# A change to a kernel

A Trainium2 kernel in raw Bass. Each change is traced through the code before it is run; then its result is given, and at the end why.

## The inputs

From the reference program:

~~~python
kernel_name = 'mk_xattn_ffn_d4_seqx_r8_4e3e4b'
~~~

The reference program's inputs, by name, type and shape:

~~~text
x: float32 [8, 128, 128]
ctx_1024: float32 [8, 120, 128]
fside_1x1xSxS2_0: float32 [1, 1, 128, 120]
mask_BxS2_if1: int32 [8, 120]
mask_BxS2_ik0: int32 [8, 120]
mask_BxSxS2_bk0: bool [8, 128, 120]
L0_xattn_Wk: float32 [128, 128]
L0_xattn_Wv: float32 [128, 128]
L0_xattn_bv: float32 [128]
L0_xattn_Wq: float32 [128, 128]
L0_xattn_bq: float32 [128]
L0_xattn_Wo: float32 [128, 128]
L0_xattn_bo: float32 [128]
L0_ffn_q_w: float32 [1024, 128]
L0_ffn_k_w: float32 [1024, 128]
L0_ffn_v_w: float32 [64, 128, 128]
L0_ffn_o_w: float32 [64, 128, 128]
L0_ffn_sel_v_w: float32 [64, 128]
L0_ffn_sel_o_w: float32 [64, 128]
L0_ffn_route_scale: float32 [1]
L1_xattn_W_Q: float32 [128, 128]
L1_xattn_b_Q: float32 [128]
L1_xattn_W_K: float32 [128, 128]
L1_xattn_b_K: float32 [128]
L1_xattn_W_V: float32 [128, 128]
L1_xattn_b_V: float32 [128]
L1_xattn_W_O: float32 [128, 128]
L1_xattn_b_O: float32 [128]
L1_ffn_W_fc: float32 [512, 128]
L1_ffn_ln_w: float32 [512]
L1_ffn_ln_b: float32 [512]
L1_ffn_W_proj: float32 [128, 512]
L2_xattn_Wq: float32 [128, 128]
L2_xattn_Wkv: float32 [128, 256]
L2_xattn_Wo: float32 [128, 128]
L2_xattn_qn_w: float32 [2, 64]
L2_xattn_kn_w: float32 [2, 64]
L2_ffn_Wg: float32 [128, 8]
L2_ffn_W1: float32 [8, 128, 256]
L2_ffn_b1: float32 [8, 256]
L2_ffn_W2: float32 [8, 256, 128]
L2_ffn_b2: float32 [8, 128]
L3_xattn_Wq: float32 [1024, 128]
L3_xattn_Wk: float32 [1024, 128]
L3_xattn_Wv: float32 [1024, 128]
L3_xattn_Wp: float32 [128, 1024]
L3_ffn_gate: float32 [8, 128]
L3_ffn_corr_bias: float32 [8]
L3_ffn_w1: float32 [8, 64, 64]
L3_ffn_w2: float32 [8, 64, 64]
L3_ffn_fc1_w: float32 [64, 128]
L3_ffn_fc2_w: float32 [128, 64]
L3_ffn_up_w: float32 [512, 128]
L3_ffn_down_w: float32 [128, 512]
~~~

## The kernel

This version passes the check below. Parts that the changes do not touch are left out, as marked.

~~~python
from contextlib import ExitStack
import concourse.bass as bass
from concourse import mybir
F32 = mybir.dt.float32
ALU = mybir.AluOpType
ACT = mybir.ActivationFunctionType
AX = mybir.AxisListType
B, S, K, D = 8, 128, 120, 128
E = 8
LANES = (0, 1)
PAIRS = B // 2
L0X, L0F, L1X, L1F, L2X, L2F, L3X, L3F = range(8)
# ... lines 13 to 15 left out
GONE = -1e30
W_SLOTS, G_SLOTS = 4, 6
# ... lines 18 to 28 left out
}
RAW = {
    "raw0x": [("wk", D), ("wq", D), ("wv", D), ("wo", D), ("bq", D), ("bv", D), ("bo", D)],
    "raw0f": [("q", H0F * D), ("k", H0F * D)],
# ... lines 33 to 63 stand in the diff
def build(nc, x_in, ctx_in, q_mask, k_mask, pair_mask, packs, experts, gates_of, out):
    with ExitStack() as stack:
        def sb(name, shape, dt=F32):
            return stack.enter_context(nc.sbuf_tensor(name, shape, dt))
        def sem(name):
            return stack.enter_context(nc.semaphore(name))
        class Step:
            def __init__(self, name, per_layer):
                self.sems = [sem(f"{name}_{lane}") for lane in LANES]
# ... lines 73 to 75 left out
            def upto(self, layer, n, pair):
                assert 1 <= n <= self.per_layer[layer]
                earlier = sum(count for of, count in self.per_layer.items() if of < layer)
                return sum(self.per_layer.values()) * pair + earlier + n
# ... lines 80 to 90 left out
            def upto(self, layer, n, pair):
                return self.per_pair * pair + self.counts[layer][n - 1]
        part, loaded = {}, {}
        for pack, members in PACKS.items():
            t = sb(f"w_{pack}", [128, width(members)])
            at = 0
            for name, n in members:
                part[pack, name] = t[:, at:at + n]
                at += n
            part[pack] = t
# ... lines 101 to 119 stand in the diff
        qk = sb("qk", [128, H0F * D])
        proj_rows = sb("proj_rows", [128, D])
        values2 = sb("values2", [128, 2 * D])
        qkn = sb("qkn", [128, 1])
        lens = sb("lens", [128, 2 * B])
        pm = sb("pm", [128, B * K], mybir.dt.uint8)
        x_next = sb("x_next", [128, 2 * D])
        ctx_front = sb("ctx_front", [128, 2 * K])
        ctx_back = sb("ctx_back", [128, 2 * K])
        x_out = sb("x_out", [128, B * D])
        weights = [sb(f"weights{i}", [128, E * D]) for i in range(W_SLOTS)]
# ... lines 131 to 148 left out
        f_route = sb("f_route", [128, 5, 256])
        f_group = sb("f_group", [128, 6, 32])
        f_gate = sb("f_gate", [128, 256])
        f_gateT = [sb(f"f_gateT{t}", [128, S]) for t in range(2)]
        f_bank = [stack.enter_context(nc.psum_tensor(f"f_bank{lane}", [128, 512], F32)) for lane in LANES]
# ... lines 154 to 170 left out
        route = sb("route", [128, 7, 16])
# ... lines 172 to 179 left out
        bank = [[stack.enter_context(nc.psum_tensor(f"bank{lane}{i}", [128, 512], F32)) for i in range(3)]
                for lane in LANES]
        raw0x = wide_a[0]
        raw0f = wide_b[0]
        raw2x = wide_a[1]
        raw_lens = wide_b[1][:, 0:2 * B * K].bitcast(mybir.dt.int32)
# ... lines 186 to 195 left out
        f_kv_ready, f_xT_ready, f_probs_ready, f_pT_ready, f_logits_ready, f_q_ready, f_v_ready, f_mixT_ready = (
            Stage(f_taken, what) for what in ("kv", "xT", "probs", "pT", "logits", "q", "v", "mixT"))
        f_computed = Course("f_computed", [
            ("var", L0X), ("xn", L0X), ("max", L0X), ("x", L0X), ("var", L0F), ("xn", L0F), ("max", L0F), ("max", L0F),
            ("x", L0F), ("var", L1X), ("mid", L1X)])
        f_var_ready, f_xn_ready, f_max_ready, f_x_ready, f_mid_ready = (
# ... lines 202 to 209 stand in the diff
        f_gates_stored = [sem(f"f_gates_stored{t}") for t in range(2)]
        f_spread_loaded = [sem(f"f_spread_loaded{i}") for i in range(G_SLOTS)]
        f_weights_loaded = [sem(f"f_weights_loaded{i}") for i in range(W_SLOTS)]
        f_gated_ready = sem("f_gated_ready")
        f_expert_psum = sem("f_expert_psum")
        x_loaded = sem("x_loaded")
        ctx_front_loaded = sem("ctx_front_loaded")
        ctx_back_loaded = [sem(f"ctx_back_loaded{lane}") for lane in LANES]
        def each(n, *extra):
            return {layer: n for layer in BACK} | dict(extra)
# ... lines 220 to 257 left out
        dve_chain = sem("dve_chain")
        pool_chain = sem("pool_chain")
        def columns(t, lane, n):
            return t[:, n * lane:n * lane + n]
        def raw(t, pack, name):
            at = 0
            for member, n in RAW[pack]:
# ... lines 265 to 322 stand in the diff
                next(streams[stream])
            for steps in streams.values():
                for _ in steps:
                    pass
        with nc.Block() as block:
            @block.sync
            def _(sp):
# ... lines 330 to 345 left out
                def front_pair(pair):
# ... lines 347 to 350 left out
                    for n in range(TILES):
# ... lines 352 to 355 left out
                        if n == 2 * W_SLOTS and pair + 1 < PAIRS:
                            for lane in LANES:
                                sp.wait_ge(f_x_bias_ready[lane], f_x_bias_ready.upto(L0X, 1, pair))
                                sp.wait_ge(f_scores_psum[lane], f_scores_psum.upto(L0X, 1, pair))
                            cols = slice(2 * D * (pair + 1), 2 * D * (pair + 2))
                            sp.dma_start(x_next[:, :], x_in[:, cols]).then_inc(x_loaded, 16)
                            cols = slice(2 * K * (pair + 1), 2 * K * (pair + 2))
                            sp.dma_start(ctx_front[:, :], ctx_in[:, cols]).then_inc(ctx_front_loaded, 16)
# ... lines 364 to 370 stand in the diff
                    if pair + 1 < PAIRS:
                        sp.wait_ge(kv_psum[lane], kv_psum.upto(L2X, 3, pair))
                        cols = slice(K * (2 * pair + 2 + lane), K * (2 * pair + 3 + lane))
                        sp.dma_start(columns(ctx_back, lane, K), ctx_in[:, cols]).then_inc(ctx_back_loaded[lane], 16)
                        yield
                    sp.wait_ge(x_ready[lane], x_ready.upto(L3F, 1, pair))
                    cols = slice(D * (2 * pair + lane), D * (2 * pair + lane + 1))
                    sp.dma_start(out[:, cols], x_out[:, cols]).then_inc(out_stored, 16)
                    yield
                def back_steps(lane):
                    for pair in range(PAIRS):
                        yield from back_lane(pair, lane)
                weave("SP", front_steps(), back_steps(0), back_steps(1))
            @block.tensor
# ... lines 385 to 396 stand in the diff
                        mm(f_bank[lane][:, 0:K], l0_key, columns(ctx_front, lane, K))
# ... lines 398 to 403 stand in the diff
                        nc.tensor.transpose(f_bank[lane][:, 0:S], f_xn[lane][:, :], ident).then_inc(f_xT_psum[lane], 1)
                        yield
# ... lines 406 to 411 left out
                    for lane in LANES:
                        pe.wait_ge(f_probs_ready[lane], f_probs_ready.upto(L0X, 1, pair))
                        nc.tensor.transpose(f_bank[lane][0:K, 0:S], f_b[lane][:, 0:K], ident).then_inc(f_pT_psum[lane], 1)
                        yield
                    for lane in LANES:
                        pe.wait_ge(f_pT_ready[lane], f_pT_ready.upto(L0X, 1, pair))
                        mm(f_bank[lane][:, 0:D], f_a[lane][0:K, 0:S], f_kv[lane][0:K, K:K + D])\
                            .then_inc(f_out_psum[lane], 1)
# ... lines 420 to 426 stand in the diff
                        yield
                    for lane in LANES:
                        pe.wait_ge(f_xT_ready[lane], f_xT_ready.upto(L0F, 1, pair))
                        mm(f_bank[lane][:, 0:128], f_xnT[lane][:, :], part["L0f", "sel"]).then_inc(f_logits_psum[lane], 1)
# ... lines 431 to 436 stand in the diff
                                pe.wait_ge(f_q_ready[lane], f_q_ready.upto(L0F, 1, pair))
                            for c in range(4):
                                at = 512 * half + 128 * c
# ... lines 440 to 470 stand in the diff
                                h = 4 * half + c
                                last = nc.tensor.transpose(f_bank[lane][:, 128 * c:128 * c + 128],
                                                           f_b[lane][:, 128 * h:128 * h + 128], ident)
                            last.then_inc(f_pT_psum[lane], 1)
                            yield
                    pe.wait_ge(f_pT_ready[0], f_pT_ready.upto(L0F, 2, pair))
                    turn_gates(1)
                    yield
                    def expert_products(n, to, first, last):
# ... lines 480 to 486 left out
                        for e in range(E):
                            ins = mm(to, gated[n % G_SLOTS][:, S * e:S * e + S],
# ... lines 489 to 512 left out
                    for h in range(H0F):
                        for lane in LANES:
                            if h == 0:
                                pe.wait_ge(f_mixT_ready[lane], f_mixT_ready.upto(L0F, 2, pair))
# ... lines 517 to 525 stand in the diff
                    pe.wait_ge(loaded["raw2x"], 16)
                    for h in range(H2X):
                        r = slice(64 * h, 64 * h + 64)
                        last = mm(bank[h][1][:, 0:D], raw(raw2x, "raw2x", "wv")[r, :], raw(raw2x, "raw2x", "wo")[r, :])
                        last.then_inc(setup_products, 1)
                    yield
                    pe.wait_ge(setup_computed, TERNARY)
# ... lines 533 to 537 left out
                    pe.wait_ge(setup_computed, PROJ_SCALED)
# ... lines 539 to 541 left out
                    last.then_inc(setup_products, 1)
                    yield
                def back_lane(pair, lane):
# ... lines 545 to 551 stand in the diff
                            pe.wait_ge(f_mid_ready[lane], f_mid_ready.upto(L1X, 1, pair))
                        else:
                            pe.wait_ge(xn_ready[lane], xn_ready.upto(layer, 1, pair))
                        nc.tensor.transpose(bank[lane][0][:, 0:S], rows[:, :], ident).then_inc(xnT_psum[lane], 1)
# ... lines 556 to 815 left out
                weave("PE", front_steps(), back_steps(0), back_steps(1))
            @block.scalar
            def _(act):
                def copy(o, i, bias=0.0, scale=1.0):
                    return nc.scalar.activation(o, i, ACT.Identity, bias=bias, scale=scale)
                def front_pair(pair):
# ... lines 822 to 843 left out
                    for lane in LANES:
                        act.wait_ge(f_logits_psum[lane], f_logits_psum.upto(L0F, 1, pair))
                        mine = f_route[:, 0, :].rearrange("p (t n c) -> p n t c", t=2, n=2)[:, lane]
                        copy(mine, f_bank[lane][:, 0:128].rearrange("p (t c) -> p t c", t=2))\
                            .then_inc(f_logits_ready[lane], 1)
                        yield
                    for half in range(2):
                        for lane in LANES:
                            act.wait_ge(f_q_psum[lane], f_q_psum.upto(L0F, half + 1, pair))
# ... lines 853 to 861 stand in the diff
                            act.wait_ge(f_max_ready[lane], f_max_ready.upto(L0F, half + 1, pair))
                            for c in range(4):
                                h = 4 * half + c
                                last = nc.scalar.activation(f_b[lane][:, 128 * h:128 * h + 128],
                                                            f_bank[lane][:, 128 * c:128 * c + 128], ACT.Exp,
                                                            bias=f_max_neg[lane][:, h:h + 1],
# ... lines 868 to 878 stand in the diff
                            copy(f_a[lane][:, 512 * half:512 * half + 512], f_bank[lane][:, :])\
                                .then_inc(f_pT_ready[lane], 1)
# ... lines 881 to 889 left out
                    for half in range(2):
                        for lane in LANES:
                            act.wait_ge(f_mix_psum[lane], f_mix_psum.upto(L0F, half + 1, pair))
# ... lines 893 to 902 stand in the diff
                        yield
                    act.wait_ge(setup_products, PROJ_BIAS)
                    copy(proj_rows[:, :], bank[1][0][:, 0:D]).then_inc(setup_taken, 1)
                    yield
                    act.wait_ge(setup_products, PROJ_TOTAL)
                    copy(proj_scratch[:, 0:D], bank[0][0][:, 0:D], scale=-1.0 / 512).then_inc(setup_taken, 1)
                    yield
                def back_lane(pair, lane):
# ... lines 911 to 1020 left out
                    nc.scalar.activation(route[:, 1, E * lane:E * lane + E], bank[lane][2][:, 0:E], ACT.Exp,
                                         scale=-1.0).then_inc(gate_exp[lane], 1)
# ... lines 1023 to 1043 left out
                weave("Activation", front_steps(), back_steps(0), back_steps(1))
            @block.gpsimd
            def _(pool):
                chain = [0]
                def link(ins):
                    chain[0] += 1
                    ins.then_inc(pool_chain, 1)
                    pool.wait_ge(pool_chain, chain[0])
                def front_pair(pair):
                    def inverse_root(lane, layer):
                        pool.wait_ge(f_var_ready[lane], f_var_ready.upto(layer, 1, pair))
# ... lines 1055 to 1062 stand in the diff
                    yield
                    for lane in LANES:
                        inverse_root(lane, L0F)
                        yield
                    if pair == 0:
                        pool.wait_ge(loaded["L1x"], 16)
# ... lines 1069 to 1075 left out
                        nc.gpsimd.tensor_tensor(x_mid_bias[pair % 2][lane][:, :], f_x[lane][:, :], part["L1x", "bo"], ALU.add)\
# ... lines 1077 to 1109 left out
                    link(nc.gpsimd.tensor_scalar(mask1[lane][:, :], part["const", "iota_k"], k_len, MASKED,
                                                 ALU.is_ge, ALU.mult))
                    nc.gpsimd.tensor_tensor(mask1[lane][:, :], mask1[lane][:, :], part["const", "causal"], ALU.add)\
# ... lines 1113 to 1124 left out
                    nc.gpsimd.tensor_scalar(row_ok[lane][:, 1:2], part["const", "iota_q"], q_len,
                                            row_ok[lane][:, 0:1], ALU.is_lt, ALU.mult).then_inc(masks_ready[lane], 1)
# ... lines 1127 to 1160 left out
                weave("Pool", front_steps(), back_steps(0), back_steps(1))
            @block.vector
            def _(dve):
                chain = [0]
                def link(ins):
                    chain[0] += 1
                    ins.then_inc(dve_chain, 1)
                    dve.wait_ge(dve_chain, chain[0])
                def ts(o, i, s1, s2, op0, op1=None):
                    if op1 is None:
                        return nc.vector.tensor_scalar(o, i, s1, None, op0)
                    return nc.vector.tensor_scalar(o, i, s1, s2, op0, op1)
                def tt(o, a, c, op):
                    return nc.vector.tensor_tensor(o, a, c, op)
                def stt(o, a, scalar, c, op0, op1):
                    return nc.vector.scalar_tensor_tensor(o, a, scalar, c, op0, op1)
                def front_pair(pair):
# ... lines 1178 to 1182 left out
                    def norm_apply(lane, layer, to, rows):
                        dve.wait_ge(f_rstd_ready[lane], f_rstd_ready.upto(layer, 1, pair))
                        return ts(to, rows, f_mean_var[lane][:, 0:1], f_rstd[lane][:, :], ALU.subtract, ALU.mult)
                    def x_done(lane, layer, ins):
# ... lines 1187 to 1200 stand in the diff
                                                negate=True).then_inc(f_max_ready[lane], 1)
                        yield
                    for lane in LANES:
                        dve.wait_ge(f_probs_ready[lane], f_probs_ready.upto(L0X, 1, pair))
                        link(nc.vector.reciprocal(f_row_inv[lane][:, 0:1], f_row_sum[lane][:, 0:1]))
                        yield
                    for lane in LANES:
                        dve.wait_ge(f_x_bias_ready[lane], f_x_bias_ready.upto(L0X, 1, pair))
                        dve.wait_ge(f_out_psum[lane], f_out_psum.upto(L0X, 1, pair))
                        x_done(lane, L0X, stt(f_x[lane][:, :], f_bank[lane][:, 0:D], f_row_inv[lane][:, 0:1],
                                              f_x_bias[lane][:, :], ALU.mult, ALU.add))
                        yield
# ... lines 1213 to 1269 stand in the diff
                        g_out = f_gate[:, 128 + 64 * lane:192 + 64 * lane].rearrange("p (h e) -> p h e", e=E)
                        last = tt(g_out, g_out, f_row_inv[lane][:, :].unsqueeze(2).broadcast_to([128, H0F, E]), ALU.mult)
                        if lane == 0:
                            link(last)
                    last.then_inc(f_gates_ready[1], 1)
# ... lines 1275 to 1306 left out
                        last = nc.vector.tensor_reduce(abs_sum[:, i:i + 1], part["L1f", name], AX.X, ALU.add,
                                                       apply_absolute_value=True)
# ... lines 1309 to 1347 left out
                def back_lane(pair, lane):
# ... lines 1349 to 1367 left out
                    first = part["const", "first"]
# ... lines 1369 to 1576 left out
                weave("DVE", front_steps(), back_steps(0), back_steps(1))
# ... lines 1578 to 1638 left out
~~~

## The check

Each version is built for the chip and then run in the instruction-level simulator with its race detector on. The run must end, and the outputs must be finite and agree with the reference within bounds. A version can fail by a data race, a semaphore race, a deadlock, NaN or inf, wrong values, a read of memory that it has not written, or a refusal by the build. The simulator fills memory that was never written with NaN and refuses most reads of bytes that still belong to an earlier tile.

## Change 1, to the kernel above

~~~diff
--- before.py
+++ after.py
@@ -33,31 +33,32 @@
     "raw2x": [("wv", D), ("wo", D)],
 }
 ORDER = {
-    "PE": "ffffff00fff0f0ffffffffffffffffffffffffffffffffffffffffffffffffffffff001010ff00ff1ff0ff100f00ff1ff01f"
-          "ffff00f1f01f1ff0ff0f1010111010ffffffffff01f0f1f0f0000f0000ff1f01000ff0f1f001f0f01f01f01f111011000101"
-          "01ff1f01011f1fffff11f10fff0f1ff0ff101ffffff10ff110ff110ff010fff0ff10f101010101f11f11f1f11ff1f111ff11"
-          "ff1f1ff101f00f101fff0f10f1111011f110fff10f1110010f1f001f1101010f1f1110f11000f101fff00f011ffff1ffff10"
-          "0ff1ff0ff1ffff101ff0001fff1ff0f1101100100f0f0ff001f00f0100f01f0001ff001f1f0f01f10f0f1ff0110111101000"
-          "000100fff1f01000110f1f00f01f01f01101f10f0001f00111f11f0f0ff1f101001010010010100110100011001101011010"
-          "1100110000101001011111011010001011010010110101101000011011110011",
-    "Activation": "fffff00fff0f0ffffffffffffffffffffffffffff0011000ff00ff0ff01010f01ff01f1ff01fffff001f1ff1ff0ff0f10101"
-          "11010ff01100000f00ff1f0100f00f100001000101111010100001101111111ff11f0ff0f1ff101f0fff0ff100ff11f01ff1"
-          "010fff0ff0ff10f01011011111111111f111f111110f100f10fff0f10111111010111100111100011110111101100100000f"
-          "f100ff1ffff1001ff01ff11ff1fffff0110fff010ff01ff0f111101000000001000100f01f00100110010f0f1ff011111000"
-          "00010ff101001001000100111001011110000010111110101010001000101011010101010011001101011010110101001000"
-          "111110101001001000011011001101111100000011111101",
-    "DVE": "fff0ff0f0fff0f0fffffffffffffffffffffffffffffffffffffffffffffffff0ff01000f000ff0ff11fff11f01101fff1ff"
-          "fffffff0f00f0001100f1ff0ff0ff1f1ffff10f0f1ff000000000000ff1f001f0000f0f10f1fff11f01101f1110f00011000"
-          "10101010f01f1f11111fffff10fffff0fff0f1001f0f0f0f0ff1f1ff1f1ff1f111111f0011011f1111f1f1ffff00f01f1ff1"
-          "1f1f1f1ff110101010f1f0f1101f11f1ff11101f101ff11001101100f1f10ff00f0010101111f11111110001000f0ffff10f"
-          "ffff1f1fff11111f0f1f0ffffffffff0000f000001010110f01ff00f0000f0ff01ff1f00ff000f101f0f01f1001100f11f01"
-          "f01f1f00100110101010f01000f0010000101f01f11f1f1ff00110f000000f01010101f11110111ff1f0f100000100111011"
-          "1100000101001101010101100100100001100101011101011111100000010101111110010010000010101010111101111",
-    "Pool": "ffffff0000ff000110011ff10011110001101110010000101111fffff10000ff100000001111011111011111100101111110"
-          "00f0ffff11011ff11101111110000000001000010010100001011101ffff0000110101010011110000110110110101000011"
+    "PE": "fff0fffffff0fffff0fffff0f0ff0fffffffffffffffffffffffffffffffffffffffff010f0ffff1ffff01ff0ffff0ff11ff"
+          "10011fff11f1f0ff1f01010100ff0f1ff1ff101ff01f1fff1010f1f10111f0ff111f1ff1f010f110ff0101f01f11f00101f0"
+          "101ff10f00010ff01f01f01f10101ff0ff10ffff00f0fff1fff00f1f0010f01f1ff01f110ffff01101001f00f1ff11f1ff10"
+          "10ff001f01ff1f101f11f01010110fff1f110f1f1f0f01ff1f110f01001000f01f01f1f01000f10ff010ff0101f010f1fff1"
+          "f0f0ff001ffff0f1f0fff00f000f10f010f01f0f00f0f10f10011011f1f001f00ff010fff01f0f10f0000f000f101ff0f001"
+          "01ff0f1f01f101001101011f0f100111f1f1ff1f1101f10f1f111f1f10ff0f11010110110011101101010101100100001110"
+          "0101001011011011010000100001100001110100100101011001101100011010111",
+    "Activation": "ffffffff0ff0fffffffffffffffff0ff00fff0fffff00ffff1fff0f010ff0f0ff1f1fff01111fff10f1f1f0ff1ff0f110100"
+          "100111f011f111001f0101ff1f111f0f10101111011101010110101100001011000001f010f0ff1fff0f10ff0f0f0f01f1ff"
+          "f10101fff10f1ff10f0ff11ff100001011001101110f01f001101110f0111f0f1f011ff01011111101110000001111000101"
+          "00000100f0f01ff1ff0ff10010f0ffff0ffff01010ff10f01000f0f0f0ff011f00f01f101101101010000f10f10000010011"
+          "0f0f100ff01f000101001f010110101011011111111111110110101010111110110101000101101011000010111001010010"
+          "1011101000000110001010100001100011011110101001100111011",
+    "DVE": "fffffffffff0ffffff0fffffff0fffff0ffffffffffffffffffffffff0fffffffffffffff0fffffff0f01ff00f0f0101ffff"
+          "f1f1101ff1fff1ffffffffff1ff1001ff1f10f0f1ff001f0f1f1fff110ff1f1001111011f11111f1f0ff0f0f11111001f1f1"
+          "f0ff0000f011000f10111ff101100100101f010fff1fff10ff101ffff010f0100f00f0f0f010ff1f0f1fff10ffffffff0f01"
+          "ff0f100000f1f1ff101f1ffff11f01ff1f001f10f01110111f010101111ff0f1f0111ff110110fff0ff1f00f001000000101"
+          "111f110f10100100f010ffff1f1f0fff011ffff0f0000f010f0f0f0f0f1f0f1fff011f0f000f0010ffff0fffff001100f0f1"
+          "10f10f0f0f01f0f1f0fff00f00f1000f0f100000011010100f0100ff0ff111ff1110110111f111100011f1f10ff0f1010ff1"
+          "101111f11010011ff1f0f1011111101010000010111010110000101010010101110001100001011100000011110000001010"
+          "1111110000001001000111101101111101",
+    "Pool": "fffff0fff0011ff0010110101101110101001101010111110000f0ffff1110ff111110010010010011001010100011101110"
+          "000f0ffff1101ff11100001000100010100111001010100000111111fff1111010101010f010101011010001001001000011"
           "1101",
-    "SP": "ffffffffffffffffffffffffffffffffffffffffffffff0fffffffffffffff1fffffffffffff0ffffffffff1ffffffffffff"
-          "1ffff0ffffffffffff1fffffffff0fffffffff1fffff0ffffffffffffffff0f011",
+    "SP": "ffffffffffffffffffffffffffffffffffffffffffffffffffffffffffffff0ff1fffffffffffffffffffff1ffffffffff0f"
+          "fffffff0fffffffffff1fffffff0ffffffffffffffffffffff1f0fff1ff001ff1ff",
 }
 def width(members):
     return sum(n for _, n in members)
@@ -101,19 +102,24 @@
             loaded[pack] = sem(f"loaded_{pack}")
         for pack in RAW:
             loaded[pack] = sem(f"loaded_{pack}")
-        inputs_loaded = sem("inputs_loaded")
+        first_ctx_back = sem("first_ctx_back")
         lens_loaded = sem("lens_loaded")
         masks_loaded = sem("masks_loaded")
         first_experts = sem("first_experts")
         out_stored = sem("out_stored")
         abs_sum = sb("abs_sum", [128, 2])
         threshold = sb("threshold", [128, 4])
+        fold_products = sem("fold_products")
+        fold_taken = sem("fold_taken")
+        rows_folded = sem("rows_folded")
+        qk_products = sem("qk_products")
+        qk_taken = sem("qk_taken")
         setup_products = sem("setup_products")
         setup_taken = sem("setup_taken")
         setup_computed = sem("setup_computed")
-        L0_PRODUCTS, QK_PRODUCTS, ABS_TOTAL, VALUES2, PROJ_BIAS, PROJ_TOTAL = 1, 3, 4, 6, 7, 8
-        L0_TAKEN, QK_TAKEN, PROJ_MEAN = 2, 4, 8
-        L0_ROWS, ABS_SUMS, TERNARY, PROJ_SCALED, SETUP_DONE = 1, 2, 3, 4, 5
+        ABS_TOTAL, VALUES2, PROJ_BIAS, PROJ_TOTAL = 1, 3, 4, 5
+        PROJ_MEAN = 4
+        ABS_SUMS, TERNARY, PROJ_SCALED, SETUP_DONE = 1, 2, 3, 4
         ident = part["const", "ident"]
         l0_fold = sb("l0_fold", [128, 4 * D])
         l0_key, l0_bq, l0_value, l0_rows = (l0_fold[:, D * i:D * i + D] for i in range(4))
@@ -202,8 +208,8 @@
             Stage(f_computed, what) for what in ("var", "xn", "max", "x", "mid"))
         f_pooled = Course("f_pooled", [("rstd", L0X), ("x_bias", L0X), ("rstd", L0F), ("rstd", L1X), ("mid_bias", L1X)])
         f_rstd_ready, f_x_bias_ready, f_mid_bias_ready = (Stage(f_pooled, what) for what in ("rstd", "x_bias", "mid_bias"))
-        f_top_ready = sem("f_top_ready")
-        f_top_exp = sem("f_top_exp")
+        f_top_ready = [sem(f"f_top_ready{t}") for t in range(2)]
+        f_top_exp = [sem(f"f_top_exp{t}") for t in range(2)]
         f_gates_ready = [sem(f"f_gates_ready{t}") for t in range(2)]
         f_gateT_psum = [sem(f"f_gateT_psum{t}") for t in range(2)]
         f_gateT_ready = [sem(f"f_gateT_ready{t}") for t in range(2)]
@@ -265,58 +271,6 @@
                 if member == name:
                     return t[:, at:at + n]
                 at += n
-        with nc.Block() as block:
-            @block.sync
-            def _(sp):
-                sp.dma_start(part["const"][:, :], packs["const"]).then_inc(loaded["const"], 16)
-                sp.dma_start(raw0x[:, 0:width(RAW["raw0x"])], packs["raw0x"]).then_inc(loaded["raw0x"], 16)
-                sp.dma_start(x_next[:, :], x_in[:, 0:2 * D]).then_inc(inputs_loaded, 16)
-                sp.dma_start(ctx_front[:, :], ctx_in[:, 0:2 * K]).then_inc(inputs_loaded, 16)
-                sp.dma_start(ctx_back[:, :], ctx_in[:, 0:2 * K]).then_inc(inputs_loaded, 16)
-                sp.dma_start(raw0f[:, :], packs["raw0f"]).then_inc(loaded["raw0f"], 16)
-                sp.dma_start(part["L0f"][:, :], packs["L0f"]).then_inc(loaded["L0f"], 16)
-                for j in range(W_SLOTS):
-                    sp.dma_start(weights[j][:, :], experts[:, E * D * j:E * D * (j + 1)]).then_inc(first_experts, 16)
-                sp.dma_start(part["L1f"][:, :], packs["L1f"]).then_inc(loaded["L1f"], 16)
-                sp.dma_start(raw2x[:, 0:2 * D], packs["raw2x"]).then_inc(loaded["raw2x"], 16)
-                sp.dma_start(raw_lens[:, 0:B * K], q_mask).then_inc(lens_loaded, 16)
-                sp.dma_start(raw_lens[:, B * K:2 * B * K], k_mask).then_inc(lens_loaded, 16)
-                sp.dma_start(pm[:, :], pair_mask).then_inc(masks_loaded, 16)
-                for pack in ("L1x", "L2x", "L2f", "L3x", "L3f"):
-                    sp.dma_start(part[pack][:, :], packs[pack]).then_inc(loaded[pack], 16)
-            @block.scalar
-            def _(act):
-                act.wait_ge(setup_products, L0_PRODUCTS)
-                nc.scalar.activation(l0_fold[:, 0:2 * D], bank[0][0][:, 0:2 * D], ACT.Identity, scale=D ** -0.5)\
-                    .then_inc(setup_taken, 1)
-                nc.scalar.activation(l0_fold[:, 2 * D:4 * D], bank[0][0][:, 2 * D:4 * D], ACT.Identity)\
-                    .then_inc(setup_taken, 1)
-                for half in range(2):
-                    act.wait_ge(setup_products, QK_PRODUCTS - 1 + half)
-                    nc.scalar.activation(qk[:, 512 * half:512 * half + 512], bank[1][half][:, :], ACT.Identity,
-                                         scale=D ** -0.5).then_inc(setup_taken, 1)
-            @block.vector
-            def _(dve):
-                dve.wait_ge(setup_taken, L0_TAKEN)
-                nc.vector.tensor_tensor(l0_rows, l0_rows, raw(raw0x, "raw0x", "bo"), ALU.add).then_inc(setup_computed, 1)
-                dve.wait_ge(inputs_loaded, 3 * 16)
-                dve.wait_ge(setup_computed, L0_ROWS)
-                dve.wait_ge(setup_taken, QK_TAKEN)
-            @block.tensor
-            def _(pe):
-                pe.wait_ge(loaded["raw0x"], 16)
-                for i, (stationary, moving) in enumerate((("wk", "wq"), ("wk", "bq"), ("wv", "wo"), ("bv", "wo"))):
-                    last = nc.tensor.matmul(bank[0][0][:, D * i:D * i + D], raw(raw0x, "raw0x", stationary),
-                                            raw(raw0x, "raw0x", moving), start=True, stop=True)
-                last.then_inc(setup_products, 1)
-                pe.wait_ge(loaded["raw0f"], 16)
-                for half in range(2):
-                    for c in range(4):
-                        h = 4 * half + c
-                        last = nc.tensor.matmul(bank[1][half][:, 128 * c:128 * c + 128],
-                                                raw(raw0f, "raw0f", "q")[:, D * h:D * h + D],
-                                                raw(raw0f, "raw0f", "k")[:, D * h:D * h + D], start=True, stop=True)
-                    last.then_inc(setup_products, 1)
         def weave(engine, front, lane0, lane1):
             streams = {"f": front, "0": lane0, "1": lane1}
             for stream in ORDER.get(engine, ""):
@@ -364,7 +318,26 @@
                     for j in range(W_SLOTS):
                         load_weights(2 * H0F * (pair + 1) + j)
                         yield
+                def first_loads():
+                    sp.dma_start(raw0x[:, 0:width(RAW["raw0x"])], packs["raw0x"]).then_inc(loaded["raw0x"], 16)
+                    sp.dma_start(x_next[:, :], x_in[:, 0:2 * D]).then_inc(x_loaded, 16)
+                    sp.dma_start(ctx_front[:, :], ctx_in[:, 0:2 * K]).then_inc(ctx_front_loaded, 16)
+                    sp.dma_start(part["const"][:, :], packs["const"]).then_inc(loaded["const"], 16)
+                    sp.dma_start(raw0f[:, :], packs["raw0f"]).then_inc(loaded["raw0f"], 16)
+                    sp.dma_start(part["L0f"][:, :], packs["L0f"]).then_inc(loaded["L0f"], 16)
+                    for j in range(W_SLOTS):
+                        sp.dma_start(weights[j][:, :], experts[:, E * D * j:E * D * (j + 1)]).then_inc(first_experts, 16)
+                    sp.dma_start(part["L1f"][:, :], packs["L1f"]).then_inc(loaded["L1f"], 16)
+                    sp.dma_start(raw2x[:, 0:2 * D], packs["raw2x"]).then_inc(loaded["raw2x"], 16)
+                    sp.dma_start(ctx_back[:, :], ctx_in[:, 0:2 * K]).then_inc(first_ctx_back, 16)
+                    sp.dma_start(raw_lens[:, 0:B * K], q_mask).then_inc(lens_loaded, 16)
+                    sp.dma_start(raw_lens[:, B * K:2 * B * K], k_mask).then_inc(lens_loaded, 16)
+                    sp.dma_start(pm[:, :], pair_mask).then_inc(masks_loaded, 16)
+                    for pack in ("L1x", "L2x", "L2f", "L3x", "L3f"):
+                        sp.dma_start(part[pack][:, :], packs[pack]).then_inc(loaded[pack], 16)
+                    yield
                 def front_steps():
+                    yield from first_loads()
                     for pair in range(PAIRS):
                         yield from front_pair(pair)
                 def back_lane(pair, lane):
@@ -385,12 +358,17 @@
             def _(pe):
                 def mm(o, lhsT, rhs, first=True, last=True):
                     return nc.tensor.matmul(o, lhsT, rhs, start=first, stop=last)
-                def keep_warm(products, idle):
-                    for _ in range(products):
-                        mm(idle[:, :], ident, part["const"][:, 0:512])
+                def fold():
+                    pe.wait_ge(loaded["raw0x"], 16)
+                    for i, (stationary, moving) in enumerate((("wk", "wq"), ("wk", "bq"), ("wv", "wo"), ("bv", "wo"))):
+                        last = mm(bank[0][0][:, D * i:D * i + D], raw(raw0x, "raw0x", stationary),
+                                  raw(raw0x, "raw0x", moving))
+                    last.then_inc(fold_products, 1)
+                    yield
                 def front_pair(pair):
-                    if pair > 0:
-                        pe.wait_ge(ctx_front_loaded, 16 * pair)
+                    pe.wait_ge(ctx_front_loaded, 16 * (pair + 1))
+                    if pair == 0:
+                        pe.wait_ge(fold_taken, 2)
                     for lane in LANES:
                         if pair > 0:
                             pe.wait_ge(f_x_ready[lane], f_x_ready.upto(L0F, 1, pair - 1))
@@ -398,6 +376,8 @@
                         mm(f_bank[lane][0:K, 128:256], columns(ctx_front, lane, K), l0_value)\
                             .then_inc(f_kv_psum[lane], 1)
                     yield
+                    if pair == 0:
+                        pe.wait_ge(loaded["const"], 16)
                     for lane in LANES:
                         pe.wait_ge(f_kv_ready[lane], f_kv_ready.upto(L0X, 1, pair))
                         pe.wait_ge(f_xn_ready[lane], f_xn_ready.upto(L0X, 1, pair))
@@ -420,7 +400,6 @@
                         yield
                     if pair == 0:
                         pe.wait_ge(loaded["L0f"], 16)
-                        keep_warm(2, bank[0][2])
                     for lane in LANES:
                         pe.wait_ge(f_xn_ready[lane], f_xn_ready.upto(L0F, 1, pair))
                         nc.tensor.transpose(f_bank[lane][:, 0:S], f_xn[lane][:, :], ident).then_inc(f_xT_psum[lane], 1)
@@ -431,6 +410,8 @@
                         yield
                     for half in range(2):
                         for lane in LANES:
+                            if pair == 0:
+                                pe.wait_ge(qk_taken, half + 1)
                             if half == 0:
                                 pe.wait_ge(f_logits_ready[lane], f_logits_ready.upto(L0F, 1, pair))
                             else:
@@ -440,31 +421,32 @@
                                 last = mm(f_bank[lane][:, 128 * c:128 * c + 128], qk[:, at:at + 128], f_xnT[lane][:, :])
                             last.then_inc(f_q_psum[lane], 1)
                             yield
-                    for half in range(2):
+                    def turn_gates(t):
+                        pe.wait_ge(f_gates_ready[t], pair + 1)
+                        nc.tensor.transpose(f_bank[0][:, 0:S], f_gate[:, 128 * t:128 * t + 128], ident)\
+                            .then_inc(f_gateT_psum[t], 1)
+                    for half in range(2):
+                        if half == 1:
+                            pe.wait_ge(f_probs_ready[0], f_probs_ready.upto(L0F, 1, pair))
+                            turn_gates(0)
+                            yield
                         for lane in LANES:
                             if half == 0:
                                 pe.wait_ge(f_q_ready[lane], f_q_ready.upto(L0F, 2, pair))
                             else:
                                 pe.wait_ge(f_probs_ready[lane], f_probs_ready.upto(L0F, 1, pair))
+                                if lane == 0:
+                                    pe.wait_ge(f_gateT_ready[0], pair + 1)
                             for c in range(4):
                                 at = 512 * half + 128 * c
                                 last = mm(f_bank[lane][:, 128 * c:128 * c + 128], f_a[lane][:, at:at + 128],
                                           f_xnT[lane][:, :])
                             last.then_inc(f_scores_psum[lane], 1)
                             yield
-                    def turn_gates(t):
-                        pe.wait_ge(f_gates_ready[t], pair + 1)
-                        nc.tensor.transpose(f_bank[0][:, 0:S], f_gate[:, 128 * t:128 * t + 128], ident)\
-                            .then_inc(f_gateT_psum[t], 1)
-                    pe.wait_ge(f_probs_ready[0], f_probs_ready.upto(L0F, 2, pair))
-                    turn_gates(0)
-                    yield
                     for half in range(2):
                         for lane in LANES:
                             if half == 0:
                                 pe.wait_ge(f_probs_ready[lane], f_probs_ready.upto(L0F, 2, pair))
-                                if lane == 0:
-                                    pe.wait_ge(f_gateT_ready[0], pair + 1)
                             else:
                                 pe.wait_ge(f_pT_ready[lane], f_pT_ready.upto(L0F, 1, pair))
                             for c in range(4):
@@ -517,9 +499,19 @@
                             expert_products(TILES * pair + 16 + 2 * h + lane, f_bank[lane][:, 0:D], h == 0, h == H0F - 1)
                             yield
                 def front_steps():
+                    yield from fold()
                     for pair in range(PAIRS):
                         yield from front_pair(pair)
                 def late_setup():
+                    pe.wait_ge(loaded["raw0f"], 16)
+                    for half in range(2):
+                        for c in range(4):
+                            h = 4 * half + c
+                            last = mm(bank[half][2][:, 128 * c:128 * c + 128], raw(raw0f, "raw0f", "q")[:, D * h:D * h + D],
+                                      raw(raw0f, "raw0f", "k")[:, D * h:D * h + D])
+                        last.then_inc(qk_products, 1)
+                        yield
+                    pe.wait_ge(fold_taken, 2)
                     pe.wait_ge(setup_computed, ABS_SUMS)
                     mm(bank[0][0][:, 0:2], part["const", "ones"], abs_sum[:, :]).then_inc(setup_products, 1)
                     yield
@@ -545,7 +537,8 @@
                     if pair == 0:
                         pe.wait_ge(setup_taken, PROJ_MEAN)
                         pe.wait_ge(setup_computed, SETUP_DONE)
-                    if pair > 0:
+                        pe.wait_ge(first_ctx_back, 16)
+                    else:
                         pe.wait_ge(ctx_back_loaded[lane], 16 * pair)
                     def turn_x(lane, layer, rows):
                         if layer == L1X:
@@ -853,9 +846,14 @@
                             copy(f_a[lane][:, 512 * half:512 * half + 512], f_bank[lane][:, :])\
                                 .then_inc(f_q_ready[lane], 1)
                             yield
-                    act.wait_ge(f_top_ready, pair + 1)
-                    nc.scalar.activation(f_group[:, 2:4, :], f_group[:, 0:2, :], ACT.Exp, scale=-1.0)\
-                        .then_inc(f_top_exp, 1)
+                    def top_exponentials(t):
+                        act.wait_ge(f_top_ready[t], pair + 1)
+                        nc.scalar.activation(f_group[:, 2:4, 16 * t:16 * t + 16], f_group[:, 0:2, 16 * t:16 * t + 16],
+                                             ACT.Exp, scale=-1.0).then_inc(f_top_exp[t], 1)
+                    def take_gates(t):
+                        act.wait_ge(f_gateT_psum[t], pair + 1)
+                        copy(f_gateT[t][:, :], f_bank[0][:, 0:S]).then_inc(f_gateT_ready[t], 1)
+                    top_exponentials(0)
                     yield
                     for half in range(2):
                         for lane in LANES:
@@ -868,11 +866,11 @@
                                                             accum_out=f_row_sum[lane][:, h:h + 1])
                             last.then_inc(f_probs_ready[lane], 1)
                             yield
-                    def take_gates(t):
-                        act.wait_ge(f_gateT_psum[t], pair + 1)
-                        copy(f_gateT[t][:, :], f_bank[0][:, 0:S]).then_inc(f_gateT_ready[t], 1)
-                    take_gates(0)
-                    yield
+                        if half == 0:
+                            take_gates(0)
+                            yield
+                            top_exponentials(1)
+                            yield
                     for half in range(2):
                         for lane in LANES:
                             act.wait_ge(f_pT_psum[lane], f_pT_psum.upto(L0F, half + 1, pair))
@@ -893,10 +891,20 @@
                             copy(f_b[lane][:, 512 * half:512 * half + 512], f_bank[lane][:, :])\
                                 .then_inc(f_mixT_ready[lane], 1)
                             yield
+                def fold():
+                    act.wait_ge(fold_products, 1)
+                    copy(l0_fold[:, 0:2 * D], bank[0][0][:, 0:2 * D], scale=D ** -0.5).then_inc(fold_taken, 1)
+                    copy(l0_fold[:, 2 * D:4 * D], bank[0][0][:, 2 * D:4 * D]).then_inc(fold_taken, 1)
+                    yield
                 def front_steps():
+                    yield from fold()
                     for pair in range(PAIRS):
                         yield from front_pair(pair)
                 def late_setup():
+                    for half in range(2):
+                        act.wait_ge(qk_products, half + 1)
+                        copy(qk[:, 512 * half:512 * half + 512], bank[half][2][:, :], scale=D ** -0.5).then_inc(qk_taken, 1)
+                        yield
                     for h in range(H2X):
                         act.wait_ge(setup_products, VALUES2 - 1 + h)
                         copy(values2[:, D * h:D * h + D], bank[h][1][:, 0:D]).then_inc(setup_taken, 1)
@@ -1055,8 +1063,12 @@
                         nc.gpsimd.tensor_tensor(f_rstd[lane][:, :], f_var_eps[lane][:, :],
                                                 part["const", "minus_half"][:, 0:1], ALU.pow)\
                             .then_inc(f_rstd_ready[lane], 1)
+                    if pair == 0:
+                        pool.wait_ge(loaded["const"], 16)
                     for lane in LANES:
                         inverse_root(lane, L0X)
+                    if pair == 0:
+                        pool.wait_ge(rows_folded, 1)
                     for lane in LANES:
                         nc.gpsimd.tensor_tensor(f_x_bias[lane][:, :], columns(x_next, lane, D), l0_rows, ALU.add)\
                             .then_inc(f_x_bias_ready[lane], 1)
@@ -1187,14 +1199,17 @@
                         ins.then_inc(f_x_ready[lane], 1)
                         dve.wait_ge(f_x_ready[lane], f_x_ready.upto(layer, 1, pair))
                         norm_stats(lane, f_x[lane][:, :])
-                    if pair > 0:
-                        dve.wait_ge(x_loaded, 16 * pair)
+                    dve.wait_ge(x_loaded, 16 * (pair + 1))
                     for lane in LANES:
                         norm_stats(lane, columns(x_next, lane, D))
                     yield
                     for lane in LANES:
                         norm_apply(lane, L0X, f_xn[lane][:, :], columns(x_next, lane, D)).then_inc(f_xn_ready[lane], 1)
                     yield
+                    if pair == 0:
+                        dve.wait_ge(fold_taken, 2)
+                        tt(l0_rows, l0_rows, raw(raw0x, "raw0x", "bo"), ALU.add).then_inc(rows_folded, 1)
+                        yield
                     for lane in LANES:
                         dve.wait_ge(f_scores_psum[lane], f_scores_psum.upto(L0X, 1, pair))
                         nc.vector.tensor_reduce(f_max_neg[lane][:, 0:1], f_bank[lane][:, 0:K], AX.X, ALU.max,
@@ -1213,57 +1228,66 @@
                     for lane in LANES:
                         norm_apply(lane, L0F, f_xn[lane][:, :], f_x[lane][:, :]).then_inc(f_xn_ready[lane], 1)
                         yield
-                    wide = [f_route[:, i, :] for i in range(5)]
-                    groups = [w.rearrange("p (g e) -> p g e", e=E) for w in wide]
-                    order = part["const", "first"].unsqueeze(1).broadcast_to([128, 32, E])
-                    best = [f_group[:, i, :] for i in range(6)]
-                    def each(i):
-                        return best[i].unsqueeze(2).broadcast_to([128, 32, E])
-                    def take_first(values, top, chosen):
-                        link(nc.vector.tensor_reduce(best[top], groups[values], AX.X, ALU.max))
-                        link(tt(groups[2], groups[values], each(top), ALU.is_equal))
-                        yield
-                        link(tt(groups[2], groups[2], order, ALU.mult))
-                        link(nc.vector.tensor_reduce(best[4], groups[2], AX.X, ALU.max))
-                        yield
-                        ins = tt(groups[chosen], groups[2], each(4), ALU.is_equal)
-                        if top == 0:
-                            link(ins)
-                            link(stt(wide[1], wide[3], GONE, wide[0], ALU.mult, ALU.add))
-                        else:
-                            ins.then_inc(f_top_ready, 1)
-                        yield
-                    for lane in LANES:
-                        dve.wait_ge(f_logits_ready[lane], f_logits_ready.upto(L0F, 1, pair))
-                    yield from take_first(0, 0, 3)
-                    yield from take_first(1, 1, 4)
+                    order = part["const", "first"].unsqueeze(1).broadcast_to([128, 16, E])
                     def maxima(half, lane):
                         dve.wait_ge(f_scores_psum[lane], f_scores_psum.upto(L0F, half + 1, pair))
                         nc.vector.tensor_reduce(f_max_neg[lane][:, 4 * half:4 * half + 4],
                                                 f_bank[lane][:, :].rearrange("p (h k) -> p h k", k=S),
                                                 AX.X, ALU.max, negate=True).then_inc(f_max_ready[lane], 1)
+                    def best_two(t):
+                        wide = [f_route[:, i, 128 * t:128 * t + 128] for i in range(5)]
+                        groups = [w.rearrange("p (g e) -> p g e", e=E) for w in wide]
+                        best = [f_group[:, i, 16 * t:16 * t + 16] for i in range(6)]
+                        for values, top, chosen in ((0, 0, 3), (1, 1, 4)):
+                            link(nc.vector.tensor_reduce(best[top], groups[values], AX.X, ALU.max))
+                            link(tt(groups[2], groups[values], best[top].unsqueeze(2).broadcast_to([128, 16, E]),
+                                    ALU.is_equal))
+                            yield
+                            link(tt(groups[2], groups[2], order, ALU.mult))
+                            link(nc.vector.tensor_reduce(best[4], groups[2], AX.X, ALU.max))
+                            yield
+                            ins = tt(groups[chosen], groups[2], best[4].unsqueeze(2).broadcast_to([128, 16, E]),
+                                     ALU.is_equal)
+                            if top == 0:
+                                link(ins)
+                                link(stt(wide[1], wide[3], GONE, wide[0], ALU.mult, ALU.add))
+                            else:
+                                ins.then_inc(f_top_ready[t], 1)
+                            yield
+                    def gates(t):
+                        wide = [f_route[:, i, 128 * t:128 * t + 128] for i in range(5)]
+                        groups = [w.rearrange("p (g e) -> p g e", e=E) for w in wide]
+                        best = [f_group[:, i, 16 * t:16 * t + 16] for i in range(6)]
+                        dve.wait_ge(f_top_exp[t], pair + 1)
+                        both = f_group[:, 2:4, 16 * t:16 * t + 16]
+                        link(ts(both, both, 1.0, None, ALU.add))
+                        link(nc.vector.reciprocal(both, both))
+                        yield
+                        link(tt(best[4], best[2], best[3], ALU.add))
+                        link(ts(best[4], best[4], 1e-9, None, ALU.max))
+                        link(nc.vector.reciprocal(best[5], best[4]))
+                        link(stt(both, both, part["L0f", "route"], best[5].unsqueeze(1).broadcast_to([128, 2, 16]),
+                                 ALU.mult, ALU.mult))
+                        yield
+                        link(tt(groups[3], groups[3], best[2].unsqueeze(2).broadcast_to([128, 16, E]), ALU.mult))
+                        link(tt(groups[4], groups[4], best[3].unsqueeze(2).broadcast_to([128, 16, E]), ALU.mult))
+                        return tt(f_gate[:, 128 * t:128 * t + 128], wide[3], wide[4], ALU.add)
+                    for lane in LANES:
+                        dve.wait_ge(f_logits_ready[lane], f_logits_ready.upto(L0F, 1, pair))
+                    yield from best_two(0)
+                    ins = yield from gates(0)
+                    ins.then_inc(f_gates_ready[0], 1)
+                    yield
                     for lane in LANES:
                         maxima(0, lane)
                         yield
-                    dve.wait_ge(f_top_exp, pair + 1)
-                    both = f_group[:, 2:4, :]
-                    link(ts(both, both, 1.0, None, ALU.add))
-                    link(nc.vector.reciprocal(both, both))
-                    yield
-                    link(tt(best[4], best[2], best[3], ALU.add))
-                    link(ts(best[4], best[4], 1e-9, None, ALU.max))
-                    link(nc.vector.reciprocal(best[5], best[4]))
-                    link(stt(both, both, part["L0f", "route"], best[5].unsqueeze(1).broadcast_to([128, 2, 32]),
-                             ALU.mult, ALU.mult))
-                    yield
-                    link(tt(groups[3], groups[3], each(2), ALU.mult))
-                    link(tt(groups[4], groups[4], each(3), ALU.mult))
-                    tt(f_gate[:, :], wide[3], wide[4], ALU.add).then_inc(f_gates_ready[0], 1)
-                    yield
+                    yield from best_two(1)
                     for lane in LANES:
                         maxima(1, lane)
                         yield
-                    dve.wait_ge(f_gates_ready[0], pair + 1)
+                    ins = yield from gates(1)
+                    link(ins)
+                    yield
                     for lane in LANES:
                         dve.wait_ge(f_probs_ready[lane], f_probs_ready.upto(L0F, 2, pair))
                         link(nc.vector.reciprocal(f_row_inv[lane][:, :], f_row_sum[lane][:, :]))
~~~

### Trace

1. The diff in order.
   - ORDER: new interleavings for PE, Activation, DVE, Pool and SP.
   - Semaphores: `inputs_loaded` goes; `first_ctx_back`, `fold_*`, `rows_folded` and `qk_*` arrive; setup constants are renumbered.
   - `f_top_ready` and `f_top_exp` become lists of two.
   - The first Block goes, with its loads, fold products, qk products and waits.
   - SP: `first_loads`. PE: `fold`, waits on `ctx_front_loaded`, `fold_taken`, `const` and `qk_taken`, `keep_warm` removed, `turn_gates(0)` moved between score halves, qk in `late_setup` on `bank[half][2]`, wait on `first_ctx_back`.
   - Activation: `top_exponentials(t)`, `take_gates(0)` moved, fold and qk copies.
   - Pool: waits on `const` and `rows_folded`. DVE: `x_loaded` wait, row fold, routing split by t.

2. Removing the Block removes a join, so each reader needs its own wait or one that covers the load through another engine. `x_next`: the first DMA raises `x_loaded` to 16, and DVE waits 16*(pair+1): 16, 32, 48, 64. The pair-0 refill follows SP waits on `f_x_bias_ready` and `f_scores_psum`, which depend on DVE and Pool having read x_next. `ctx_front_loaded` counts the same way on PE. Neither semaphore has two DMAs in flight, which closes the partial-increment worry.

3. `ctx_back`: one DMA raises `first_ctx_back` to 16; PE in pair 0 waits it in both lanes. Later pairs wait `ctx_back_loaded[lane]` at 16*pair: 16, 32, 48. Refills come after `kv_psum` of the previous pair. Closed.

4. Can PE read l0_fold early? PE writes four 128-column products to `bank[0][0]` after `loaded["raw0x"]`, with no accumulation. ACT waits `fold_products` 1 and copies twice, `fold_taken` 2. PE waits 2 before using `l0_key`. DVE waits 2 before `tt(l0_rows, l0_rows, ...)`; raw0x is covered through PE. Pool waits `rows_folded` 1 before reading l0_rows. The next write of `bank[0][0]`, the abs total, follows `pe.wait_ge(fold_taken, 2)`.

5. Constants: is `const` loaded before use? PE waits before its first transpose with `ident`; Pool waits before `minus_half`. DVE's `first` in `best_two` comes after `f_logits_ready`, which follows PE's wait. The late product with `ones` comes at the third `0` of PE's string, after the PE wait in its third front step. DVE's norm_stats body is left out; no const read is printed there.

6. Renumbering. `setup_products`: abs total 1, two value products 2 and 3, proj bias 4, proj total 5, matching 1, 3, 4, 5. ACT waits VALUES2-1+h = 2, 3. `setup_taken`: two values, proj_rows, proj_scratch = 4 = PROJ_MEAN. `setup_computed`: the row fold leaves it, so 2..5 becomes 1..4. No count is stale.

7. Does the qk move starve the front? If late_setup rides lane 0 (the placement is left out), PE's string starts `fff0fffffff0fffff0`: the qk halves are issued after 3 and 10 front steps. PE's front steps are fold 1, kv 2, transposes 3-4, scores 5-6, pT 7-8, out 9-10, L0F transposes 11-12, logits 13-14, first q 15. So both products precede the first wait on `qk_taken`. ACT's string `ffffffff0ff0` takes the first half after 8 front steps, which need DVE's L0X maxima and, of PE's steps, only earlier ones. PE's third `0` needs ABS_SUMS after step 15; DVE reaches its early `0` positions on row, max, x and routing work that PE has already fed. No cycle appears.

8. qk banks and bytes. `bank[0][2]` and `bank[1][2]` hold 512 fp32 each, exactly one bank. ACT copies qk before the values2 and proj copies, so `setup_taken` 4 comes after both reads; the Trainium skill's ScalarE FIFO supports that order. Back lanes in pair 0 wait PROJ_MEAN, so reuse of bank 2 follows. raw0f is read by PE before its SETUP_DONE wait; raw0x's `bo` is read in DVE's third front step, ahead of its late work. Aliases of wide_a and wide_b in left-out lines cannot be traced further.

9. Routing slices. ACT's `mine` places t at 128t, lane at 64n. `best_two(t)` reads 128t..128t+127, 16 groups of 8, and writes f_group columns 16t..16t+15. For t=0 these are 0..127 and 0..15; for t=1, 128..255 and 16..31: disjoint. `both` is [128,2,16], and the broadcast of best[5] has that shape. The group gates for t=1 are `g_out`'s 128..255.

10. Chained hazards on DVE. The last `tt` of `best_two` is not linked, but increments `f_top_ready[t]`; ACT waits it, raises `f_top_exp[t]`, and gates waits that, so groups[4] and best[4] are safe. `gates(0)` increments `f_gates_ready[0]` only on the final add. `gates(1)` ends in `link(ins)`, so `g_out` is read after the add has finished. Counts are pair+1: 1 first, 3 in pair 2, 4 last. Since `return tt(...)` passes through `yield from`, `ins` is the instruction.

11. `f_bank[0]` in the moved transpose: is the half-0 score tile still being read? PE waits `f_probs_ready[0]` upto(L0F,1), and those exponentials wait for the DVE maxima, so both readers are done. PE writes the gate transpose, ACT `take_gates(0)` reads, and PE's half-1 lane-0 scores wait `f_gateT_ready[0]`. Later pT waits probs 2. The bank-by-bank guard that the Trainium skill's PSUM page asks for holds.

12. Cycle test: DVE best_two(0), gates(0), maxima(0), best_two(1), maxima(1), gates(1). ACT: top 0, probs half 0, take 0, top 1, probs half 1. PE: scores 0, turn 0, scores 1. gates(0) needs top 0, which follows the q copies; turn 0 needs gates(0) and probs 0; top 1 needs best_two(1), which needs nothing from scores half 1. The order is acyclic.

13. Reuse in the next pair: f_gateT[0] is rewritten earlier. The expert products consumed spreads loaded from the stored gates before `f_x_ready` of that pair, and next-pair work waits that. f_gate[0:128] rewriting follows logits PE issues after its transposes. Both close.

14. No fault is found. The riskiest new access is the gate transpose into f_bank[0] between score halves, closed by the `f_probs_ready` and `f_gateT_ready` waits. Remaining doubt lies in the long ORDER strings, whose late steps are not fully traced, the unseen semaphore total, and left-out aliases. The forecast is a pass.

Verdict before the run: it passes the check (chance of passing: 79 in 100).

### Result

The version passed the check. It also gave the right result on a Trainium2 chip.

## Why change 1 passed

A near version deadlocked:

~~~text
DeadlockException: Deadlock detected!
simulate(): machine quiescent with 41 timeline(s) still parked — deadlock:
  core 0 I-4540: parked on SemWait { wait: SyncWait { sync_type: semaphore, id: 124, ant_name: Some("f_products_0"), wait_mode: sem_ge_imm, wait_value: Some(8), wait_reg: None }, receive_overhead_ns: 8 }
  core 0 I-557: parked on SemWait { wait: SyncWait { sync_type: semaphore, id: 120, ant_name: Some("qk_taken"), wait_mode: sem_ge_imm, wait_value: Some(1), wait_reg: None }, receive_overhead_ns: 12 }
[cut]
~~~

From that version to this one:

~~~diff
--- before.py
+++ after.py
@@ -33,5 +33,32 @@
     "raw2x": [("wv", D), ("wo", D)],
 }
-ORDER = {}
+ORDER = {
+    "PE": "fff0fffffff0fffff0fffff0f0ff0fffffffffffffffffffffffffffffffffffffffff010f0ffff1ffff01ff0ffff0ff11ff"
+          "10011fff11f1f0ff1f01010100ff0f1ff1ff101ff01f1fff1010f1f10111f0ff111f1ff1f010f110ff0101f01f11f00101f0"
+          "101ff10f00010ff01f01f01f10101ff0ff10ffff00f0fff1fff00f1f0010f01f1ff01f110ffff01101001f00f1ff11f1ff10"
+          "10ff001f01ff1f101f11f01010110fff1f110f1f1f0f01ff1f110f01001000f01f01f1f01000f10ff010ff0101f010f1fff1"
+          "f0f0ff001ffff0f1f0fff00f000f10f010f01f0f00f0f10f10011011f1f001f00ff010fff01f0f10f0000f000f101ff0f001"
+          "01ff0f1f01f101001101011f0f100111f1f1ff1f1101f10f1f111f1f10ff0f11010110110011101101010101100100001110"
+          "0101001011011011010000100001100001110100100101011001101100011010111",
+    "Activation": "ffffffff0ff0fffffffffffffffff0ff00fff0fffff00ffff1fff0f010ff0f0ff1f1fff01111fff10f1f1f0ff1ff0f110100"
+          "100111f011f111001f0101ff1f111f0f10101111011101010110101100001011000001f010f0ff1fff0f10ff0f0f0f01f1ff"
+          "f10101fff10f1ff10f0ff11ff100001011001101110f01f001101110f0111f0f1f011ff01011111101110000001111000101"
+          "00000100f0f01ff1ff0ff10010f0ffff0ffff01010ff10f01000f0f0f0ff011f00f01f101101101010000f10f10000010011"
+          "0f0f100ff01f000101001f010110101011011111111111110110101010111110110101000101101011000010111001010010"
+          "1011101000000110001010100001100011011110101001100111011",
+    "DVE": "fffffffffff0ffffff0fffffff0fffff0ffffffffffffffffffffffff0fffffffffffffff0fffffff0f01ff00f0f0101ffff"
+          "f1f1101ff1fff1ffffffffff1ff1001ff1f10f0f1ff001f0f1f1fff110ff1f1001111011f11111f1f0ff0f0f11111001f1f1"
+          "f0ff0000f011000f10111ff101100100101f010fff1fff10ff101ffff010f0100f00f0f0f010ff1f0f1fff10ffffffff0f01"
+          "ff0f100000f1f1ff101f1ffff11f01ff1f001f10f01110111f010101111ff0f1f0111ff110110fff0ff1f00f001000000101"
+          "111f110f10100100f010ffff1f1f0fff011ffff0f0000f010f0f0f0f0f1f0f1fff011f0f000f0010ffff0fffff001100f0f1"
+          "10f10f0f0f01f0f1f0fff00f00f1000f0f100000011010100f0100ff0ff111ff1110110111f111100011f1f10ff0f1010ff1"
+          "101111f11010011ff1f0f1011111101010000010111010110000101010010101110001100001011100000011110000001010"
+          "1111110000001001000111101101111101",
+    "Pool": "fffff0fff0011ff0010110101101110101001101010111110000f0ffff1110ff111110010010010011001010100011101110"
+          "000f0ffff1101ff11100001000100010100111001010100000111111fff1111010101010f010101011010001001001000011"
+          "1101",
+    "SP": "ffffffffffffffffffffffffffffffffffffffffffffffffffffffffffffff0ff1fffffffffffffffffffff1ffffffffff0f"
+          "fffffff0fffffffffff1fffffff0ffffffffffffffffffffff1f0fff1ff001ff1ff",
+}
 def width(members):
     return sum(n for _, n in members)
~~~

The easiest place to break is PE's new wait `pe.wait_ge(qk_taken, half + 1)`. The front stream waits there for copies of products that `late_setup`, a back-stream step, issues on the same PE queue. `weave` issues steps as ORDER lists them, then drains `streams.values()`, front first.

With `ORDER = {}`, PE gets every front step before any late step. It stops at its first q product, and the raw0f products stand behind it, so `qk_taken` never reaches 1. The message prints exactly `qk_taken` with wait value 1 at I-557, likely PE. I-4540 waits for `f_products_0` at 8. That is likely Activation's wait for lane 0's first q product: kv, xT, scores, pT, out, xT and logits make seven, and q is the eighth.

In the passing version PE's string starts `fff0fffffff0fffff0`. The `0` steps after 3 and 10 front steps issue both halves, and the first q product is front step 15. Activation's `ffffffff0ff0` issues the two copies after 8 and 10 front steps, before its q copies. The rule comes from the code (`weave` and program order on one queue); the message confirms it.

The trace in hindsight. Step 7 decided it: it counted the two qk products ahead of the first wait on `qk_taken`, and the recount gives 3, 10 and 15 as stated. The placement of `late_setup` in lane 0's stream, the score steps and most Activation front steps rest on left-out lines, as do step 8's aliases and part of step 13. Step 14 ranked the gate transpose as the riskiest access, while the near run points to the ORDER strings it listed as doubt. The pass settles the open doubts about the later ORDER steps, semaphore total and aliases for the tested run, and the chip run gave the right result.

To carry over. When setup work moves from a joined block into woven streams, count on each engine that the steps producing a semaphore stand before that queue's first wait depending on it, including what the default drain order would do.
